# A change to a kernel

A Trainium2 kernel in raw Bass. Each change is traced through the code before it is run; then its result is given, and at the end why.

## The inputs

From the reference program:

~~~python
kernel_name = 'mk_seq_postln_d1_jaxref_r8_e10f01'
~~~

The reference program's inputs, by name, type and shape:

~~~text
L0_attn_x: float32 [8, 512, 128]
L0_attn_Wq: float32 [128, 128]
L0_attn_bq: float32 [128]
L0_attn_Wk: float32 [128, 128]
L0_attn_bk: float32 [128]
L0_attn_Wv: float32 [128, 128]
L0_attn_bv: float32 [128]
L0_attn_Wo: float32 [128, 128]
L0_attn_bo: float32 [128]
L0_attn_phase_modulators: float32 [16, 16]
L0_attn_interference_weights: float32 [16]
L0_ffn_index_b: int32 [256]
L0_ffn_index_t: int32 [256]
L0_ffn_sw1: float32 [64, 128]
L0_ffn_sb1: float32 [64]
L0_ffn_sw2: float32 [64, 128]
L0_ffn_sb2: float32 [64]
L0_ffn_sw3: float32 [128, 64]
L0_ffn_sb3: float32 [128]
L0_ffn_s_ln_g: float32 [64]
L0_ffn_s_ln_b: float32 [64]
L0_ffn_sg_w: float32 [1, 128]
L0_ffn_sg_b: float32 [1]
L0_ffn_eg_w: float32 [8, 128]
L0_ffn_eg_b: float32 [8]
L0_ffn_exp_bias: float32 [8]
L0_ffn_ew1: float32 [8, 64, 128]
L0_ffn_eb1: float32 [8, 64]
L0_ffn_ew2: float32 [8, 64, 128]
L0_ffn_eb2: float32 [8, 64]
L0_ffn_ew3: float32 [8, 128, 64]
L0_ffn_eb3: float32 [8, 128]
L0_ffn_sel_ln_g: float32 [64]
L0_ffn_sel_ln_b: float32 [64]
~~~

## The kernel

This version passes the check below. Parts that the changes do not touch are left out, as marked.

~~~python
from contextlib import ExitStack
import numpy as np
import concourse.bass as bass
from concourse import mybir
ALU = mybir.AluOpType
ACT = mybir.ActivationFunctionType
AX = mybir.AxisListType
F32 = mybir.dt.float32
F32R = mybir.dt.float32r
I32 = mybir.dt.int32
P = 128
B, S, E = 8, 512, 128
H, D = 16, 8
W = 16
HID = 64
EXPERTS = 8
M = 256
NB = 4
NG = B // NB
T = S // P
GT = NB * T
NT = B * T
UNITS = NG * H
L = 32
SCALE = float(1.0 / np.sqrt(D))
EPS = 1e-5
MAGIC = float(1.5 * 2 ** 23)
TWO_PI_PARTS = (6.28125, 0.0019350051879882812, 3.019916050561733e-07)
RSQRT_MAGIC = float(0x5f3759df)
NEWTON_STEPS = 3
SLOTS = 3
W_GROUPS = [(0, 3), (3, 3), (6, 3), (9, 3), (12, 2), (14, 2)]
NWG = len(W_GROUPS)
FIRST_OF = {w0: g for g, (w0, n) in enumerate(W_GROUPS)}
LAST_OF = {w0 + n - 1: g for g, (w0, n) in enumerate(W_GROUPS)}
SLOT_OF = {w: w - w0 for w0, n in W_GROUPS for w in range(w0, w0 + n)}
R_S = 3 * D
R_AUG = R_S + 2
HIGH_BITS = -4096
PREP_LINKS = 6
A = D + 1
VPAD = (SLOTS - 1) * A
LOOP_TILES, LOOP_CHUNKS = 2, GT // 2
TAIL_TILES, TAIL_CHUNKS = 4, GT // 4
KERR = 2.7e-18 * 1e6
COS_ONE = 2.0 ** -12 / KERR * 0.99
E_LOADS = 16 * 11
MOE_DONE = 7
FF_STEPS = {1: 1, 5: 2, 8: 3, 12: 4, 17: 5, 20: 6, 24: 7}
FF_EXP_STEP = 14
def postln_kernel(nc, a):
    with ExitStack() as ctx:
        def sb(name, shape, dt=F32):
            return ctx.enter_context(nc.sbuf_tensor(name, shape, dt))
        def sem(name):
            return ctx.enter_context(nc.semaphore(name))
# ... lines 57 to 77 left out
        w_head = sb("w_head", [P, 2, 3, L])
# ... lines 79 to 91 left out
        class Chunk:
            def __init__(self, name, tiles, at=None):
                self.k, self.name, self.at = tiles, name, at
                self.xr = self.buffer("xr", E)
# ... lines 96 to 108 left out
            def buffer(self, field, n):
                if self.at is None:
                    view = sb(f"{self.name}_{field}", [P, self.k * n])[:]
                else:
                    view = self.at[:, 0:self.k * n]
                    self.at = self.at[:, self.k * n:]
                return view.rearrange("p (k n) -> p k n", k=self.k)
# ... lines 116 to 118 left out
        CHUNK_SIZE = TAIL_TILES * 8 * E
# ... lines 120 to 123 left out
        def scratch(n):
            taken[0] += n
            return flat_s[:, taken[0] - n:taken[0]]
        MT = M // P
        EC = EXPERTS * HID // P
        moe = Chunk("moe", 2 * MT, scratch(2 * MT * 8 * E))
        ew = scratch(3 * EC * P).rearrange("p (i c d) -> p i c d", i=3, c=EC)
        ew_t = scratch((3 * EC + 1) * P).rearrange("p (c d) -> p c d", d=P)
        eb12 = scratch(2 * EXPERTS * HID).rearrange("p (i n) -> p i n", i=2)
        hx = scratch(2 * MT * EXPERTS * HID).rearrange("p (i j n) -> p i j n", i=2, j=MT)
        zx = scratch(MT * (EC + 1) * P).rearrange("p (j c n) -> p j c n", j=MT, c=EC + 1)
        zx_t = scratch(MT * (EC + 1) * P).rearrange("p (j c n) -> p j c n", j=MT, c=EC + 1)
        G = 1 + EXPERTS
        gate_rows = scratch(P)
        gate_t = scratch(G)
        gate_b = scratch(G + EXPERTS)
        gates = scratch(MT * G).rearrange("p (j g) -> p j g", j=MT)
        biased = scratch(MT * EXPERTS).rearrange("p (j g) -> p j g", j=MT)
        chosen = scratch(MT * EXPERTS).rearrange("p (j g) -> p j g", j=MT)
        best = scratch(MT).rearrange("p (j o) -> p j o", o=1)
        pair = scratch(MT * 2).rearrange("p (j g) -> p j g", j=MT)
        order = sb("order", [P, EXPERTS])
        index = sb("index", [P, 3, MT], I32)
        flag = sb("flag", [P, 1], I32)
        x_sq = sb("x_sq", [P, NT + 1])
        bound = probs[:, 1, 4 * W * H:]
        ones = bound[:, 0:P]
        w_sq = bound[:, P:3 * P]
        b_rows = bound[:, 3 * P:5 * P].rearrange("p (i e) -> p i e", i=2)
        by_head = bound[:, 5 * P:5 * P + 2 * H].rearrange("p (i h) -> p i h", i=2)
        x_squares = probs[:, 0, 0:NT * E].rearrange("p (j e) -> p j e", e=E)
        wave = [probs[:, i // 4, (i % 4) * NB * S:(i % 4 + 1) * NB * S].rearrange("p (b k) -> p b k", b=NB) for i in range(8)]
        cos_small = sb("cos_small", [P, 3, NB])
        psum = ctx.enter_context(nc.psum_tensor("psum", [P, 8, S], F32))
        prep = psum[:, 0:4, :]
        o_ps = [psum[:, 4, :], psum[:, 5, :]]
        ot_ps = psum[:, 6, :].rearrange("p (j l) -> p j l", l=L)
        misc = psum[:, 7, :]
        names = ("x_loaded x2_loaded sw3_zeroed w_loaded ffw_loaded pm_loaded xg_loaded masks_zeroed b_zeroed masks_ready low_step xn_stored m_ready "
                 "i_loaded i_ready e_loaded e_zeroed ew_turned ew_ready gathered scattered m_pe m_dve m_act "
                 "b2_loaded x_squared r_ready r_max ones_ready w_summed bound_chain flag_ready "
                 "c_free c_staged c_proj c_qkv c_vturned c_v c_scores c_angle c_cos c_max c_exp c_sum c_turned "
                 "c_copied c_out c_tile c_chain "
                 "c2_step cos_done x_turned x_copied staged proj_done qkv_ready scores_done max_done mrow_done "
                 "qa_ready st_done st_copied exp_done pv_done o_copied ot_done rz_done norm_done comb_done prep_chain chain "
                 "ffw_turned ffw_ready xr_loaded xb_ready cs_ready x1_ready x1_stored y2_ready out_stored "
                 "ff_pe1 ff_pe2 ff_pe3 ff_pe4 ff_pe6 ff_pe7 ff_dve1 ff_dve3 ff_dve4 ff_dve5 ff_dve6 ff_exp "
                 "x1b_ready").split()
        s = {n: sem(n) for n in names}
        x_dram = a["L0_attn_x"].rearrange("b (t p) e -> p (b t) e", p=P)
        out_dram = a["out"].rearrange("b (t p) e -> p (b t) e", p=P)
        x1_dram = a["x1"].rearrange("(j p) e -> p j e", p=P)
        def on_all(ap, n):
            return ap.rearrange("(o n) -> o n", o=1).broadcast_to([P, n])
        def chunk_of(c):
            return tail_chunks[c], LOOP_CHUNKS + c, GT + c * TAIL_TILES
        def one_way(eng):
            eng.wait_ge(s["flag_ready"], 1)
            return eng.value_load(flag[0:1, 0:1], min_val=0, max_val=1)
        class Linked:
            def __init__(self, dve, chain, base):
                self.dve, self.chain, self.base, self.n = dve, chain, base, 0
            def __call__(self, ins):
                self.n += 1
                ins.then_inc(self.chain, 1)
                self.dve.wait_ge(self.chain, self.base + self.n)
        C_WAVE = 12
        C_TILE = 1 + W * C_WAVE
        C_UNIT = T * C_TILE
        def cos_pe(pe):
            with pe.Fori(0, UNITS) as u:
                pe.wait_ge(s["c_staged"], u + 1)
                pe.wait_ge(s["c_free"], u + 1)
                pe.wait_ge(s["xg_loaded"], u // H * 16 + 16)
                for i in range(3):
                    for b in range(NB):
                        last = nc.tensor.matmul(prep[L * b:L * b + L, i, :], w_head[:, 0, i, :],
                                                x_group[:, b * S:(b + 1) * S], start=True, stop=True)
                last.then_inc(s["c_proj"], 1)
                pe.wait_ge(s["c_qkv"], u + 1)
                for qt in range(T):
                    last = nc.tensor.transpose(prep[:, 3, qt * P:(qt + 1) * P], v_t[:, qt * P:(qt + 1) * P], ident[:])
                last.then_inc(s["c_vturned"], 1)
                pe.wait_ge(s["c_v"], u + 1)
                for qt in range(T):
                    n1 = u * T + (qt + 1)
                    for b in range(NB):
                        last = nc.tensor.matmul(prep[:, b, :], q_t[L * b:L * b + D, qt * P:(qt + 1) * P],
                                                k_t[L * b:L * b + D, :], start=True, stop=True)
                    last.then_inc(s["c_scores"], 1)
                    pe.wait_ge(s["c_sum"], n1)
                    for b in range(NB):
                        for kt in range(T):
                            last = nc.tensor.transpose(psum[:, 4 + b, kt * P:(kt + 1) * P],
                                                       wave[4][:, b, kt * P:(kt + 1) * P], ident[:])
                    last.then_inc(s["c_turned"], 1)
                    pe.wait_ge(s["c_copied"], n1)
                    for b in range(NB):
                        for kt in range(T):
                            last = nc.tensor.matmul(prep[:, 0, b * D:(b + 1) * D], wave[5][:, b, kt * P:(kt + 1) * P],
                                                    v_pad[:, 0, b * T + kt, VPAD:VPAD + D], start=(kt == 0), stop=(kt == T - 1))
                    last.then_inc(s["c_out"], 1)
                    pe.wait_ge(s["c_tile"], n1)
        def cos_act(act):
            with act.Fori(0, UNITS) as u:
                for qt in range(T):
                    with act.Fori(0, W) as w:
                        t1 = (u * T + qt) * W + w + 1
                        act.wait_ge(s["c_angle"], t1)
                        nc.scalar.activation(wave[2], wave[1], ACT.Sin, bias=half_pi[:, 0:1], scale=-1.0).then_inc(s["c_cos"], 1)
                        act.wait_ge(s["c_max"], t1)
                        for b in range(NB):
                            last = nc.scalar.activation(wave[3][:, b, :], wave[2][:, b, :], ACT.Exp, bias=cos_small[:, 0, b:b + 1],
                                                        accum_out=cos_small[:, 1, b:b + 1])
                        last.then_inc(s["c_exp"], 1)
        def cos_dve(dve):
            with dve.Fori(0, UNITS) as u:
                dve.wait_ge(s["c_proj"], u + 1)
                nc.vector.tensor_scalar(v_t[:], prep[:, 2, :], b_head[:, 0, 2:3], None, ALU.add)
                nc.vector.tensor_scalar(q_t[:], prep[:, 0, :], b_head[:, 0, 0:1], SCALE, ALU.add, ALU.mult)
                nc.vector.tensor_scalar(k_t[:], prep[:, 1, :], b_head[:, 0, 1:2], None, ALU.add).then_inc(s["c_qkv"], 1)
                dve.wait_ge(s["c_vturned"], u + 1)
                nc.vector.tensor_copy(v_pad[:, 0, :, VPAD:VPAD + A].rearrange("p (b t) e -> p t b e", b=NB),
                                      prep[:, 3, :].rearrange("p (t b l) -> p t b l", t=T, b=NB)[:, :, :, 0:A]).then_inc(s["c_v"], 1)
                for qt in range(T):
                    n1 = u * T + (qt + 1)
                    base = u * C_UNIT + qt * C_TILE
                    dve.wait_ge(s["c_scores"], n1)
                    nc.vector.memset(wave[4], 0.0)
                    with dve.Fori(0, W) as w:
                        link = Linked(dve, s["c_chain"], base + w * C_WAVE)
                        t1 = (u * T + qt) * W + w + 1
                        link(nc.vector.tensor_scalar(wave[0], prep, c2_head[:, 0, bass.ds(w, 1)], None, ALU.mult))
                        link(nc.vector.scalar_tensor_tensor(out=wave[1], in0=wave[0], scalar=KERR, in1=wave[0],
                                                            op0=ALU.mult, op1=ALU.mult))
                        link(nc.vector.tensor_scalar(wave[2], wave[1], float(1 / (2 * np.pi)), MAGIC, ALU.mult, ALU.add))
                        link(nc.vector.tensor_scalar(wave[2], wave[2], MAGIC, None, ALU.subtract))
                        for part in TWO_PI_PARTS:
                            link(nc.vector.scalar_tensor_tensor(out=wave[1], in0=wave[2], scalar=-part, in1=wave[1],
                                                                op0=ALU.mult, op1=ALU.add))
                        link(nc.vector.scalar_tensor_tensor(out=wave[1], in0=wave[1], scalar=-1.0, in1=wave[1],
                                                            op0=ALU.mult, op1=ALU.max))
                        nc.vector.tensor_scalar(wave[1], wave[1], float(np.pi), None, ALU.min).then_inc(s["c_angle"], 1)
                        dve.wait_ge(s["c_cos"], t1)
                        link(nc.vector.tensor_tensor(wave[2], wave[2], wave[0], ALU.mult))
                        nc.vector.tensor_reduce(cos_small[:, 0, :], wave[2], AX.X, ALU.max, negate=True).then_inc(s["c_max"], 1)
                        dve.wait_ge(s["c_exp"], t1)
                        link(nc.vector.reciprocal(cos_small[:, 2, :], cos_small[:, 1, :]))
                        link(nc.vector.tensor_scalar(cos_small[:, 2, :], cos_small[:, 2, :], iw[:, bass.ds(w, 1)], None, ALU.mult))
                        for b in range(NB):
                            last = nc.vector.scalar_tensor_tensor(out=wave[4][:, b, :], in0=wave[3][:, b, :],
                                                                  scalar=cos_small[:, 2, b:b + 1], in1=wave[4][:, b, :],
                                                                  op0=ALU.mult, op1=ALU.add)
                        link(last)
                        assert link.n == C_WAVE, link.n
                    nc.vector.tensor_copy(cos_small[:, 2, 0:1], cos_small[:, 1, 0:1]).then_inc(s["c_sum"], 1)
                    dve.wait_ge(s["c_turned"], n1)
                    nc.vector.tensor_copy(wave[5], psum[:, 4:8, :]).then_inc(s["c_copied"], 1)
                    dve.wait_ge(s["c_out"], n1)
                    g, h = u // H, u % H
                    nc.vector.tensor_copy(
                        comb[:, bass.ds(g * GT + qt, NB, T), bass.ds(h * D, D)],
                        prep[:, 0, 0:NB * D].rearrange("p (b d) -> p b d", d=D)).then_inc(s["c_tile"], 1)
                nc.vector.tensor_copy(cos_small[:, 2, 0:1], cos_small[:, 1, 0:1]).then_inc(s["comb_done"], 1)
                nc.vector.tensor_copy(cos_small[:, 2, 0:1], cos_small[:, 1, 0:1]).then_inc(s["c_free"], 1)
        block = ctx.enter_context(nc.Block())
        @block.sync
        def _(sp):
            sp.dma_start(x_rows[:, 0:GT, :], x_dram[:, 0:GT, :]).then_inc(s["x_loaded"], 16)
            sp.dma_start(x_rows[:, GT:NT, :], x_dram[:, GT:NT, :]).then_inc(s["x2_loaded"], 16)
            for i, name in enumerate(("L0_attn_bq", "L0_attn_bk")):
                sp.dma_start(b_rows[:, i, :], on_all(a[name], E)).then_inc(s["b2_loaded"], 16)
            for i, name in enumerate(("L0_ffn_index_b", "L0_ffn_index_t")):
                sp.dma_start(index[:, i, :], a[name].rearrange("(j p) -> p j", p=P), allow_slow_non_contiguous=True) \
                    .then_inc(s["i_loaded"], 16)
            sp.wait_ge(s["sw3_zeroed"], 1)
            for dst, name in ((w_o[:], "L0_attn_Wo"), (sw12[0:HID, :], "L0_ffn_sw1"), (sw12[HID:P, :], "L0_ffn_sw2"),
                              (sw3[:, 0, 0, :], "L0_ffn_sw3"), (sw3[:, 1, 1, :], "L0_ffn_sw3")):
                sp.dma_start(dst, a[name]).then_inc(s["ffw_loaded"], 16)
            for i, at, name, n in ((BO, 0, "L0_attn_bo", E), (SB12, 0, "L0_ffn_sb1", HID), (SB12, HID, "L0_ffn_sb2", HID),
                                   (SB3, 0, "L0_ffn_sb3", E), (LN_S, 0, "L0_ffn_s_ln_g", HID), (LN_S, HID, "L0_ffn_s_ln_b", HID),
                                   (LN_X, 0, "L0_ffn_sel_ln_g", HID), (LN_X, HID, "L0_ffn_sel_ln_b", HID)):
                sp.dma_start(rows[:, i, at:at + n], on_all(a[name], n)).then_inc(s["ffw_loaded"], 16)
            sp.wait_ge(s["x_copied"], NT // 4)
            sp.dma_start(a["x_next"], x_next).then_inc(s["xn_stored"], 16)
            sp.wait_ge(s["xn_stored"], 16)
            fast = one_way(sp)
            with sp.If(fast == 1):
                sp.wait_ge(s["proj_done"], H)
                sp.dma_start(x_group[:], a["x_next"]).then_inc(s["xg_loaded"], 16)
            with sp.Else():
                sp.wait_ge(s["c_proj"], H)
                sp.dma_start(x_group[:], a["x_next"]).then_inc(s["xg_loaded"], 16)
            with sp.Fori(0, LOOP_CHUNKS) as k:
                tile = bass.ds(k * LOOP_TILES, LOOP_TILES)
                sp.dma_start(loop_chunk.xr, x_dram[:, tile, :]).then_inc(s["xr_loaded"], 16)
                sp.wait_ge(s["x1_ready"], k + 1)
                sp.dma_start(x1_dram[:, tile, :], loop_chunk.x1).then_inc(s["x1_stored"], 16)
                sp.wait_ge(s["y2_ready"], k + 2)
                sp.dma_start(out_dram[:, tile, :], loop_chunk.y).then_inc(s["out_stored"], 16)
            sp.wait_ge(s["comb_done"], UNITS)
            for c in range(TAIL_CHUNKS):
                ch, k, t0 = chunk_of(c)
                sp.dma_start(ch.xr, x_dram[:, t0:t0 + ch.k, :]).then_inc(s["xr_loaded"], 16)
            for c in range(TAIL_CHUNKS):
                ch, k, t0 = chunk_of(c)
                sp.wait_ge(s["x1_ready"], k + 1)
                sp.dma_start(x1_dram[:, t0:t0 + ch.k, :], ch.x1).then_inc(s["x1_stored"], 16)
            for c in range(TAIL_CHUNKS):
                ch, k, t0 = chunk_of(c)
                sp.wait_ge(s["y2_ready"], k + 2)
                sp.dma_start(out_dram[:, t0:t0 + ch.k, :], ch.y).then_inc(s["out_stored"], 16)
            sp.wait_ge(s["x1_stored"], 16 * (1 + LOOP_CHUNKS + TAIL_CHUNKS))
            sp.wait_ge(s["out_stored"], 16 * (1 + LOOP_CHUNKS + TAIL_CHUNKS))
        @block.gpsimd
        def _(pool):
            nc.gpsimd.memset(ident[:], 0.0).then_inc(s["masks_zeroed"], 1)
            nc.gpsimd.memset(w_head[:], 0.0).then_inc(s["masks_zeroed"], 1)
            pool.wait_ge(s["masks_zeroed"], 2)
            nc.gpsimd.affine_select(out=ident[:], in_=ident[:], compare_op=ALU.not_equal, fill=1.0, base=0,
                                    pattern=[[-1, P]], channel_multiplier=1).then_inc(s["masks_ready"], 1)
            def stage(n, p, done=s["staged"]):
                h = n % H
                for part in range(3):
                    m = 2 if part else 3
                    nc.gpsimd.tensor_copy(w_head[:, p, 0:m, part * D:(part + 1) * D], w_qkv[:, 0:m, bass.ds(h * D, D)])
                nc.gpsimd.tensor_copy(b_head[:, p, :], b_qkv[:, :, bass.ds(h, 1)])
                nc.gpsimd.tensor_copy(c2_head[:, p, :], c2[:, :, bass.ds(h, 1)]).then_inc(done, 1)
            def add_rows(ch, k, loaded):
                pool.wait_ge(s["xr_loaded"], loaded)
                nc.gpsimd.tensor_tensor(ch.xb, ch.xr, rows[:, BO:BO + 1, :].broadcast_to([P, ch.k, E]), ALU.add) \
                    .then_inc(s["xb_ready"], 1)
            def add_sb3(ch, k):
                pool.wait_ge(s["x1_ready"], k + 1)
                nc.gpsimd.tensor_tensor(ch.x1b, ch.x1, rows[:, SB3:SB3 + 1, :].broadcast_to([P, ch.k, E]), ALU.add) \
                    .then_inc(s["x1b_ready"], 1)
            pool.wait_ge(s["w_loaded"], 16 * 31)
            pool.wait_ge(s["c2_step"], 7)
            stage(0, 0)
            pool.wait_ge(s["r_ready"], 1)
            nc.gpsimd.partition_all_reduce(x_sq[:, NT:NT + 1], x_sq[:, NT:NT + 1], P, bass.bass_isa.ReduceOp.max) \
                .then_inc(s["r_max"], 1)
            fast = one_way(pool)
            with pool.If(fast == 1):
                for g in range(NG):
                    if g == 1:
                        pool.wait_ge(s["ffw_loaded"], 16 * 13)
                        pool.wait_ge(s["comb_done"], H)
                    with pool.Fori(g * H // 2, (g + 1) * H // 2) as i:
                        for half in range(2):
                            pool.wait_ge(s["exp_done"], (i * 2 + half) * W + 1)
                            if g == 1 and half == 0:
                                k = i - H // 2
                                nc.gpsimd.tensor_copy(comb_chunk[:], comb[:, bass.ds(k * LOOP_TILES, LOOP_TILES), :]) \
                                    .then_inc(s["cs_ready"], 1)
                            stage(i * 2 + half + 1, 1 - half)
                            if g == 1 and half == 0:
                                add_rows(loop_chunk, k, k * 16 + 16)
                                add_sb3(loop_chunk, k)
            with pool.Else():
                with pool.Fori(0, UNITS) as u:
                    pool.wait_ge(s["c_free"], u + 1)
                    stage(u, 0, s["c_staged"])
                pool.wait_ge(s["ffw_loaded"], 16 * 13)
                with pool.Fori(0, LOOP_CHUNKS) as k:
                    pool.wait_ge(s["c_free"], UNITS + 1)
                    pool.wait_ge(s["y2_ready"], k + 1)
                    nc.gpsimd.tensor_copy(comb_chunk[:], comb[:, bass.ds(k * LOOP_TILES, LOOP_TILES), :]) \
                        .then_inc(s["cs_ready"], 1)
                    add_rows(loop_chunk, k, k * 16 + 16)
                    add_sb3(loop_chunk, k)
            pool.wait_ge(s["xr_loaded"], 16 * (LOOP_CHUNKS + TAIL_CHUNKS))
            for c in range(TAIL_CHUNKS):
                add_rows(*chunk_of(c)[:2], 16 * (LOOP_CHUNKS + TAIL_CHUNKS))
            for c in range(TAIL_CHUNKS):
                add_sb3(*chunk_of(c)[:2])
            pool.wait_ge(s["i_ready"], 1)
            pool.wait_ge(s["x1_stored"], 16 * (1 + LOOP_CHUNKS + TAIL_CHUNKS))
            for j in range(MT):
                pool.indirect_dma_start(moe.x1[:, j, :], None, a["x1"], bass.IndirectOffsetOnAxis(index[:, 2, j:j + 1], 0)) \
                    .then_inc(s["gathered"], 16)
            pool.wait_ge(s["m_dve"], MOE_DONE)
            pool.wait_ge(s["out_stored"], 16 * (1 + LOOP_CHUNKS + TAIL_CHUNKS))
            for j in range(MT):
                pool.indirect_dma_start(a["out"].rearrange("b t e -> (b t) e"), bass.IndirectOffsetOnAxis(index[:, 2, j:j + 1], 0),
                                        moe.y[:, j, :], None).then_inc(s["scattered"], 16)
            pool.wait_ge(s["scattered"], 16 * MT)
        @block.scalar
        def _(act):
            act.dma_start(pm[:, 0, :], on_all(a["L0_attn_phase_modulators"].rearrange("w h -> (w h)"), W * H)) \
                .then_inc(s["pm_loaded"], 16)
            act.dma_start(iw[:], on_all(a["L0_attn_interference_weights"], W)).then_inc(s["pm_loaded"], 16)
            for i, name in enumerate(("L0_attn_Wq", "L0_attn_Wk", "L0_attn_Wv")):
                act.dma_start(w_qkv[:, i, :], a[name]).then_inc(s["w_loaded"], 16)
            act.wait_ge(s["b_zeroed"], 2)
            for i, name in enumerate(("L0_attn_bq", "L0_attn_bk", "L0_attn_bv")):
                for b in range(NB):
                    for part in range(1 if i == 2 else 3):
                        r0 = L * b + D * part
                        act.dma_start(b_qkv[r0:r0 + D, i, :], a[name].rearrange("(h d) -> d h", d=D),
                                      allow_slow_non_contiguous=True).then_inc(s["w_loaded"], 16)
            act.wait_ge(s["c2_step"], 6)
            nc.scalar.activation(pm[:, 3, :], pm[:, 2, :], ACT.Sin, bias=half_pi[:, 0:1], scale=-1.0).then_inc(s["cos_done"], 1)
            act.preload_act_table(ACT.Exp)
            act.wait_ge(s["x_loaded"], 16)
            act.wait_ge(s["x2_loaded"], 16)
            for j in range(NT):
                last = nc.scalar.activation(x_squares[:, j, :], x_rows[:, j, :], ACT.Square, accum_out=x_sq[:, j:j + 1])
            last.then_inc(s["x_squared"], 1)
            act.wait_ge(s["x_squared"], 1)
            def exp_of_h(ch, k):
                act.wait_ge(s["ff_dve4"], k + 1)
                nc.scalar.activation(ch.e, ch.h[:, :, 0:HID], ACT.Exp, scale=-1.0).then_inc(s["ff_exp"], 1)
            fast = one_way(act)
            with act.If(fast == 1):
                for g in range(NG):
                    with act.Fori(g * H // 2, (g + 1) * H // 2) as i:
                        for p in range(2):
                            u = i * 2 + p
                            act.wait_ge(s["st_copied"], u * T + T)
                            act.wait_ge(s["staged"], u + 1)
                            for w in range(W):
                                if g == 1 and p * W + w == FF_EXP_STEP:
                                    exp_of_h(loop_chunk, i - H // 2)
# ... lines 448 to 473 left out
        def in_parts(link, which, done):
            for i, src, dst in which:
                last = nc.vector.tensor_scalar(high[:, i, :].bitcast(I32), src[:].bitcast(I32), HIGH_BITS, None, ALU.bitwise_and)
            link(last)
            for i, src, dst in which:
                last = nc.vector.tensor_scalar(high[:, i, :], high[:, i, :], low_rows[:, i, 1:2], None, ALU.mult)
            link(last)
            for i, src, dst in which:
                last = nc.vector.scalar_tensor_tensor(out=dst[:], in0=src[:], scalar=low_rows[:, i, 0:1], in1=high[:, i, :],
                                                      op0=ALU.mult, op1=ALU.add)
            last.then_inc(done, 1)
        def prep_pe(pe, step, n, p, group, first=False):
            def banks(j):
                return psum[:, 4:8, :] if first and j % 2 else prep
            if step == 1:
                pe.wait_ge(s["staged"], n + 1)
                if not first:
                    pe.wait_ge(s["st_copied"], n * T)
                if not first:
                    pe.wait_ge(s["xg_loaded"], group * 16 + 16)
# ... lines 494 to 515 left out
            if 4 + T <= step < 4 + 2 * T:
# ... lines 517 to 519 left out
                else:
                    pe.wait_ge(s["st_copied"], n * T + (kt - 1 if first else kt))
                for b in range(NB):
                    last = nc.tensor.matmul(banks(kt)[:, b, :], k_s[L * b:L * b + R_AUG, kt * P:(kt + 1) * P],
                                            q_s[L * b:L * b + R_AUG, :], start=True, stop=True)
                last.then_inc(s["st_done"], 1)
        def prep_dve(dve, step, n, p, first=False):
            def banks(j):
                return psum[:, 4:8, :] if first and j % 2 else prep
            if step == 1:
                dve.wait_ge(s["proj_done"], n + 1)
                link = Linked(dve, s["prep_chain"], n * PREP_LINKS)
                nc.vector.tensor_scalar(v_t[:], prep[:, 2, :], b_head[:, p, 2:3], None, ALU.add)
                nc.vector.tensor_scalar(q_t[:], prep[:, 0, :], b_head[:, p, 0:1], SCALE, ALU.add, ALU.mult)
                link(nc.vector.tensor_scalar(k_t[:], prep[:, 1, :], b_head[:, p, 1:2], None, ALU.add))
                in_parts(link, ((0, q_t, q_s), (1, k_t, k_s)), s["qkv_ready"])
            if 2 <= step < 2 + T:
                qt = step - 2
                dve.wait_ge(s["scores_done"], n * T + (qt + 1))
                nc.vector.tensor_reduce(m_pad[:, qt, :].rearrange("p (b l) -> p b l", l=L)[:, :, R_S:R_S + 1],
                                        banks(qt), AX.X, ALU.max, negate=True).then_inc(s["max_done"], 1)
                if qt == T - 1:
                    dve.wait_ge(s["max_done"], n * T + T)
                    cols = m_pad[:].rearrange("p t (b l) -> p t b l", l=L)
                    nc.vector.tensor_copy(cols[:, :, :, R_S + 1], cols[:, :, :, R_S]).then_inc(s["m_ready"], 1)
            if step == 2 + T:
                dve.wait_ge(s["mrow_done"], n + 1)
                nc.vector.tensor_copy(v_pad[:, p, :, VPAD:VPAD + A].rearrange("p (b t) e -> p t b e", b=NB),
                                      prep[:, 1, :].rearrange("p (t b l) -> p t b l", t=T, b=NB)[:, :, :, 0:A])
                link = Linked(dve, s["prep_chain"], n * PREP_LINKS + PREP_LINKS // 2)
                link(nc.vector.tensor_tensor(q_t[:], prep[:, 0, :], q_t[:], ALU.add))
                in_parts(link, ((0, q_t, q_s),), s["qa_ready"])
            if 4 + T <= step < 4 + 2 * T:
                kt = step - 4 - T
                dve.wait_ge(s["st_done"], n * T + (kt + 1))
                nc.vector.tensor_copy(s_t[:, p, kt * NB * S:(kt + 1) * NB * S],
                                      banks(kt).rearrange("p b q -> p (b q)")).then_inc(s["st_copied"], 1)
        def tile_of(bank, j, n=E):
            return bank[:, j * E:j * E + n]
        def ff_pe(pe, stage, ch, k, bank, source=None):
            if stage == 1:
                for j in range(ch.k):
# ... lines 562 to 589 left out
        def silu_times(link, ch):
            nc.vector.tensor_tensor(ch.u, ch.h[:, :, 0:HID], ch.h[:, :, HID:E], ALU.mult)
            link(nc.vector.tensor_scalar(ch.e, ch.e, 1.0, None, ALU.add))
            link(nc.vector.reciprocal(ch.e, ch.e))
            link(nc.vector.tensor_tensor(ch.u, ch.u, ch.e, ALU.mult))
        def normalised(link, ch, src, n, dst, done=None, tiles=None):
            for j in range(tiles or ch.k):
                last = nc.vector.bn_stats(ch.stats[:, j, :], src[:, j, :])
# ... lines 598 to 602 left out
            link(nc.vector.tensor_tensor(var, sq_e, sq_o, ALU.add))
            nc.vector.tensor_scalar(ch.mean, ch.mean, 0.5, None, ALU.mult)
            nc.vector.tensor_scalar(var, var, 1.0 / n, EPS, ALU.mult, ALU.add)
            link(nc.vector.scalar_tensor_tensor(out=y, in0=t, scalar=0.25, in1=t, op0=ALU.mult, op1=ALU.mult))
            link(nc.vector.tensor_tensor(var, var, y, ALU.add))
            link(nc.vector.tensor_scalar(t.bitcast(I32), var.bitcast(I32), 1, None, ALU.logical_shift_right))
            link(nc.vector.tensor_scalar(y.bitcast(I32), t.bitcast(I32), -1.0, RSQRT_MAGIC, ALU.mult, ALU.add))
            for _ in range(NEWTON_STEPS):
# ... lines 611 to 613 left out
            for j in range(tiles or ch.k):
                last = nc.vector.tensor_scalar(dst[:, j, :], src[:, j, :], ch.mean[:, j, :], ch.rstd[:, j, :],
                                               ALU.subtract, ALU.mult)
            if done is not None:
                last.then_inc(done, 1)
            else:
# ... lines 620 to 657 left out
        CHUNK_LINKS = 2 * LINKS_2 + LINKS_5
        STAGES = (1, 2, 3, 4, 5, 6, 7)
        def tail_bank(stage, c):
            return psum[:, 4 * (stage % 2) + c, :]
        def experts_weights_pe(pe):
            pe.wait_ge(s["e_loaded"], E_LOADS)
            for i in range(3):
                for c in range(EC):
                    nc.tensor.transpose(tile_of(psum[:, 4 + i, :], c), ew[:, i, c, :], ident[:])
            nc.tensor.transpose(psum[:, 7, 0:G], gate_rows[0:G, :], ident[0:G, 0:G]).then_inc(s["ew_turned"], 1)
        def experts_weights_dve(dve):
            dve.wait_ge(s["ew_turned"], 1)
            for i in range(3):
                nc.vector.tensor_copy(ew_t[:, i * EC:(i + 1) * EC, :].rearrange("p c d -> p (c d)"), psum[:, 4 + i, :])
            nc.vector.tensor_copy(gate_t, psum[:, 7, 0:G]).then_inc(s["ew_ready"], 1)
# ... lines 673 to 703 left out
        def experts_dve(dve, link):
            def wide(ap, n):
                return ap.broadcast_to([P, MT, n])
            def two(bank):
                return bank[:, 0:MT * E].rearrange("p (j e) -> p j e", e=E)
            def by_expert(ap):
                return ap.rearrange("p j (e h) -> p j e h", h=HID)
# ... lines 711 to 721 left out
            dve.wait_ge(s["m_act"], 1)
            link(nc.vector.tensor_scalar(gates, gates, 1.0, None, ALU.add))
            link(nc.vector.reciprocal(gates, gates))
            scores = gates[:, :, 1:G]
# ... lines 726 to 781 left out
        def _(pe):
            def turn_x(g):
                pe.wait_ge(s["x_loaded" if g == 0 else "x2_loaded"], 16)
                for q in range(4):
                    n = g * 4 + q
                    if q >= 2:
                        pe.wait_ge(s["x_copied"], n - 1)
                    for j in range(4):
                        last = nc.tensor.transpose(psum[:, 4 + q % 2, j * P:(j + 1) * P], x_rows[:, n * 4 + j, :], ident[:])
                    last.then_inc(s["x_turned"], 1)
# ... lines 792 to 796 left out
            for step in range(W):
                prep_pe(pe, step, 0, 0, 0, first=True)
            pe.wait_ge(s["st_copied"], T)
            turn_x(1)
            pe.wait_ge(s["ffw_loaded"], 16 * 13)
# ... lines 802 to 812 left out
                            def turn_products(wg):
                                n1 = u * NWG + (wg + 1)
                                pe.wait_ge(s["o_copied"], n1 + 2)
                                pe.wait_ge(s["norm_done"], n1)
                                for qt in range(T):
                                    last = nc.tensor.transpose(psum[:, 6, qt * P:(qt + 1) * P],
                                                               o_sb[:, wg % 2, qt * P:(qt + 1) * P], ident[:])
                                last.then_inc(s["ot_done"], 1)
# ... lines 821 to 861 left out
        @block.vector
        def _(dve):
            nc.vector.memset(b_qkv[:, 0, :], 0.0).then_inc(s["b_zeroed"], 1)
            nc.vector.memset(b_qkv[:, 1:3, :], 1.0).then_inc(s["b_zeroed"], 1)
            nc.vector.memset(sw3[:], 0.0).then_inc(s["sw3_zeroed"], 1)
            nc.vector.memset(half_pi[:], float(np.pi / 2))
            nc.vector.memset(m_pad[:], 0.0).then_inc(s["xg_loaded"], 16)
            nc.vector.memset(v_pad[:], 0.0)
            nc.vector.memset(r_z[:], 0.0).then_inc(s["pv_done"], 2)
            nc.vector.memset(o_sb[:, 0, 0:1], 0.0).then_inc(s["norm_done"], 1)
            nc.vector.memset(loop_chunk.nt, 0.0).then_inc(s["y2_ready"], 1)
            nc.vector.memset(cos_small[:], 0.0).then_inc(s["c_free"], 1)
            nc.vector.memset(loop_chunk.rstd, 0.0).then_inc(s["x1_stored"], 16)
            nc.vector.memset(loop_chunk.mean, 0.0).then_inc(s["out_stored"], 16)
            for e in range(EXPERTS):
                nc.vector.memset(order[:, e:e + 1], float(EXPERTS - e))
            dve.wait_ge(s["i_loaded"], 32)
            nc.vector.scalar_tensor_tensor(out=index[:, 2, :], in0=index[:, 0, :], scalar=float(S), in1=index[:, 1, :],
                                           op0=ALU.mult, op1=ALU.add).then_inc(s["i_ready"], 1)
            dve.wait_ge(s["masks_ready"], 1)
            link = Linked(dve, s["low_step"], 0)
            by_batch = ident[:].rearrange("p (b l) -> p b l", l=L)
            nc.vector.tensor_reduce(low_rows[:, 0, 0:1], by_batch[:, :, 2 * D:3 * D], AX.XY, ALU.add)
            nc.vector.tensor_reduce(low_rows[:, 0, 1:2], by_batch[:, :, R_S + 1:R_S + 2], AX.XY, ALU.add)
            link(nc.vector.tensor_reduce(low_rows[:, 1, 0:1], by_batch[:, :, D:2 * D], AX.XY, ALU.add))
            link(nc.vector.tensor_tensor(low_rows[:, 0, 0:1], low_rows[:, 0, 0:1], low_rows[:, 0, 1:2], ALU.add))
            link(nc.vector.tensor_scalar(low_rows[:, :, 1:2], low_rows[:, :, 0:1], -2.0, 1.0, ALU.mult, ALU.add))
            dve.wait_ge(s["pm_loaded"], 32)
            nc.vector.tensor_scalar(iw[:], iw[:], 1.0 / W, None, ALU.mult)
            nc.vector.tensor_scalar(pm[:, 1, :], pm[:, 0, :], float(1 / (2 * np.pi)), MAGIC, ALU.mult, ALU.add).then_inc(s["c2_step"], 1)
            dve.wait_ge(s["c2_step"], 1)
            nc.vector.tensor_scalar(pm[:, 1, :], pm[:, 1, :], MAGIC, None, ALU.subtract).then_inc(s["c2_step"], 1)
            dve.wait_ge(s["c2_step"], 2)
            for i, part in enumerate(TWO_PI_PARTS):
                nc.vector.scalar_tensor_tensor(out=pm[:, 0, :], in0=pm[:, 1, :], scalar=-part, in1=pm[:, 0, :],
                                               op0=ALU.mult, op1=ALU.add).then_inc(s["c2_step"], 1)
                dve.wait_ge(s["c2_step"], 3 + i)
            nc.vector.scalar_tensor_tensor(out=pm[:, 2, :], in0=pm[:, 0, :], scalar=-1.0, in1=pm[:, 0, :],
                                           op0=ALU.mult, op1=ALU.max).then_inc(s["c2_step"], 1)
            dve.wait_ge(s["cos_done"], 1)
            nc.vector.tensor_tensor(c2[:].rearrange("p w h -> p (w h)"), pm[:, 3, :], pm[:, 3, :], ALU.mult).then_inc(s["c2_step"], 1)
            def copy_x(g):
                for q in range(4):
                    dve.wait_ge(s["x_turned"], g * 4 + q + 1)
                    nc.vector.tensor_copy((x_group[:], x_next)[g][:, q * S:(q + 1) * S], psum[:, 4 + q % 2, :]).then_inc(s["x_copied"], 1)
            link = Linked(dve, s["bound_chain"], 0)
            nc.vector.memset(ones, 1.0)
            dve.wait_ge(s["w_loaded"], 16 * 31)
            w_qk = w_qkv[:, 0:2, :].rearrange("p i e -> p (i e)")
            nc.vector.tensor_tensor(w_sq, w_qk, w_qk, ALU.mult).then_inc(s["ones_ready"], 1)
            copy_x(0)
            dve.wait_ge(s["x_squared"], 1)
            nc.vector.tensor_reduce(x_sq[:, NT:NT + 1], x_sq[:, 0:NT], AX.X, ALU.max).then_inc(s["r_ready"], 1)
            dve.wait_ge(s["b2_loaded"], 32)
            link(nc.vector.tensor_tensor(b_rows, b_rows, b_rows, ALU.mult))
            dve.wait_ge(s["r_max"], 1)
            dve.wait_ge(s["w_summed"], 1)
            link(nc.vector.scalar_tensor_tensor(out=w_sq.rearrange("p (i e) -> p i e", i=2),
                                                in0=psum[:, 7, 0:2 * E].rearrange("p (i e) -> p i e", i=2),
                                                scalar=x_sq[:, NT:NT + 1], in1=b_rows, op0=ALU.mult, op1=ALU.add))
            link(nc.vector.tensor_reduce(by_head, w_sq.rearrange("p (i h d) -> p i h d", i=2, d=D), AX.X, ALU.add))
            link(nc.vector.tensor_tensor(by_head[:, 0, :], by_head[:, 0, :], by_head[:, 1, :], ALU.mult))
            link(nc.vector.tensor_reduce(by_head[:, 1, 0:1], by_head[:, 0, :], AX.X, ALU.max))
            nc.vector.tensor_scalar(flag[:], by_head[:, 1, 0:1], COS_ONE / (4 * SCALE * SCALE), None, ALU.is_le) \
                .then_inc(s["flag_ready"], 1)
            for step in range(W):
                prep_dve(dve, step, 0, 0, first=True)
            copy_x(1)
            dve.wait_ge(s["x_copied"], 8)
            nc.vector.memset(psum[:, 4:6, :], 0.0).then_inc(s["o_copied"], 2)
            dve.wait_ge(s["xn_stored"], 16)
            dve.wait_ge(s["ffw_turned"], 1)
            nc.vector.tensor_copy(sw12_t[:], psum[:, 7, 0:P])
            nc.vector.tensor_copy(sw3_t[:].rearrange("p a n -> p (a n)"), psum[:, 7, P:3 * P]).then_inc(s["ffw_ready"], 1)
            fast = one_way(dve)
            with dve.If(fast == 1):
                for g in range(NG):
                    with dve.Fori(g * H // 2, (g + 1) * H // 2) as i:
                        link = Linked(dve, s["chain"], (i - H // 2) * CHUNK_LINKS)
                        for p in range(2):
                            u = i * 2 + p
                            def weigh(wg):
                                w0, n = W_GROUPS[wg]
                                n1 = u * NWG + (wg + 1)
                                dve.wait_ge(s["ot_done"], n1)
                                ot = ot_ps[:, :, 0:n * A].rearrange("p j (r e) -> p j r e", e=A)
                                rz = r_z[:, 0:GT * n].rearrange("p (j r) -> p j r", r=n)
                                nc.vector.reciprocal(rz, ot[:, :, :, D]).then_inc(s["rz_done"], 1)
                                dve.wait_ge(s["rz_done"], n1 * 2 - 1)
                                nc.vector.tensor_tensor(rz, rz, iw[:, w0:w0 + n].rearrange("p (o r) -> p o r", o=1)
                                                        .broadcast_to([P, GT, n]), ALU.mult).then_inc(s["rz_done"], 1)
                                dve.wait_ge(s["rz_done"], n1 * 2)
                                nc.vector.tensor_tensor(
                                    weighted[:, w0:w0 + n, :].rearrange("p r (j d) -> p j r d", d=D), ot[:, :, :, 0:D],
                                    rz.rearrange("p j (r o) -> p j r o", o=1).broadcast_to([P, GT, n, D]),
                                    ALU.mult).then_inc(s["norm_done"], 1)
                            for w in range(W):
                                if w in LAST_OF:
                                    wg = LAST_OF[w]
                                    dve.wait_ge(s["pv_done"], u * W + (w + 3))
                                    nc.vector.tensor_copy(o_sb[:, wg % 2, :], o_ps[wg % 2]).then_inc(s["o_copied"], 1)
                                prep_dve(dve, w, u + 1, 1 - p)
                                if w in FIRST_OF and w > 0:
                                    weigh(FIRST_OF[w] - 1)
                                m = p * W + w
                                if g == 1 and m in FF_STEPS:
                                    ff_dve(dve, FF_STEPS[m], loop_chunk, i - H // 2, misc, link)
                            weigh(NWG - 1)
                            dve.wait_ge(s["norm_done"], u * NWG + (NWG + 1))
                            nc.vector.tensor_reduce(
                                comb[:, bass.ds(g * GT, GT), bass.ds((u - g * H) * D, D)].rearrange("p (b t) e -> p t b e", b=NB),
                                weighted[:].rearrange("p w (t b d) -> p t b d w", t=T, b=NB), AX.X, ALU.add) \
                                .then_inc(s["comb_done"], 1)
                        if g == 1:
                            assert link.n == CHUNK_LINKS, (link.n, CHUNK_LINKS)
            with dve.Else():
                cos_dve(dve)
                with dve.Fori(0, LOOP_CHUNKS) as k:
                    link = Linked(dve, s["chain"], k * CHUNK_LINKS)
                    for stage in STAGES:
                        ff_dve(dve, stage, loop_chunk, k, misc, link)
            link = Linked(dve, s["chain"], LOOP_CHUNKS * CHUNK_LINKS)
            nc.vector.memset(zx, 0.0)
            nc.vector.memset(ew_t[:, 3 * EC, :], 0.0).then_inc(s["e_zeroed"], 1)
            for stage in STAGES:
                if stage == 3:
                    experts_weights_dve(dve)
# ... lines 989 to 992 left out
_INS = ['L0_attn_x', 'L0_attn_Wq', 'L0_attn_bq', 'L0_attn_Wk', 'L0_attn_bk', 'L0_attn_Wv', 'L0_attn_bv', 'L0_attn_Wo',
# ... lines 994 to 997 left out
_OUT = (8, 512, 128)
def kernel(**inputs):
# ... lines 1000 to 1005 left out
    for name in _INS:
        x = _np.ascontiguousarray(inputs[name])
        arrays[f"in_{name}_dram"] = x
        args[name] = nc.dram_tensor(f"in_{name}_dram", x.shape, _mybir.dt.from_np(x.dtype), kind="ExternalInput").ap()
    args["x1"] = nc.dram_tensor("x1_dram", (4096, 128), _mybir.dt.float32, kind="Internal").ap()
    args["x_next"] = nc.dram_tensor("x_next_dram", (128, 2048), _mybir.dt.float32, kind="Internal").ap()
    args["out"] = nc.dram_tensor("out_0_dram", _OUT, _mybir.dt.float32, kind="ExternalOutput").ap()
# ... lines 1013 to 1016 left out
~~~

## The check

Each version is built for the chip and then run in the instruction-level simulator with its race detector on. The run must end, and the outputs must be finite and agree with the reference within bounds. A version can fail by a data race, a semaphore race, a deadlock, NaN or inf, wrong values, a read of memory that it has not written, or a refusal by the build. The simulator fills memory that was never written with NaN and refuses most reads of bytes that still belong to an earlier tile.

## Change 1, to the kernel above

~~~diff
--- before.py
+++ after.py
@@ -188,7 +188,7 @@
                 ins.then_inc(self.chain, 1)
                 self.dve.wait_ge(self.chain, self.base + self.n)
         C_WAVE = 12
-        C_TILE = 1 + W * C_WAVE
+        C_TILE = W * C_WAVE
         C_UNIT = T * C_TILE
         def cos_pe(pe):
             with pe.Fori(0, UNITS) as u:
@@ -284,8 +284,9 @@
                     nc.vector.tensor_copy(
                         comb[:, bass.ds(g * GT + qt, NB, T), bass.ds(h * D, D)],
                         prep[:, 0, 0:NB * D].rearrange("p (b d) -> p b d", d=D)).then_inc(s["c_tile"], 1)
+                dve.wait_ge(s["c_tile"], u * T + T)
                 nc.vector.tensor_copy(cos_small[:, 2, 0:1], cos_small[:, 1, 0:1]).then_inc(s["comb_done"], 1)
-                nc.vector.tensor_copy(cos_small[:, 2, 0:1], cos_small[:, 1, 0:1]).then_inc(s["c_free"], 1)
+                nc.vector.tensor_copy(cos_small[:, 2, 1:2], cos_small[:, 1, 1:2]).then_inc(s["c_free"], 1)
         block = ctx.enter_context(nc.Block())
         @block.sync
         def _(sp):
@@ -381,6 +382,7 @@
                                 add_rows(loop_chunk, k, k * 16 + 16)
                                 add_sb3(loop_chunk, k)
             with pool.Else():
+                pool.wait_ge(s["st_copied"], T)
                 with pool.Fori(0, UNITS) as u:
                     pool.wait_ge(s["c_free"], u + 1)
                     stage(u, 0, s["c_staged"])
@@ -922,7 +924,7 @@
             link(nc.vector.tensor_reduce(by_head, w_sq.rearrange("p (i h d) -> p i h d", i=2, d=D), AX.X, ALU.add))
             link(nc.vector.tensor_tensor(by_head[:, 0, :], by_head[:, 0, :], by_head[:, 1, :], ALU.mult))
             link(nc.vector.tensor_reduce(by_head[:, 1, 0:1], by_head[:, 0, :], AX.X, ALU.max))
-            nc.vector.tensor_scalar(flag[:], by_head[:, 1, 0:1], COS_ONE / (4 * SCALE * SCALE), None, ALU.is_le) \
+            nc.vector.tensor_scalar(flag[:], by_head[:, 1, 0:1], COS_ONE / (4 * SCALE * SCALE), None, ALU.is_gt) \
                 .then_inc(s["flag_ready"], 1)
             for step in range(W):
                 prep_dve(dve, step, 0, 0, first=True)
~~~

### Trace

1. Hunks in order:
 - `C_TILE = W * C_WAVE`: the base of each `c_chain` wait goes from 193 to 192 per tile.
 - `dve.wait_ge(s["c_tile"], u * T + T)` is added before the `comb_done` copy.
 - The `c_free` copy moves to column 1 of `cos_small`.
 - Pool waits `st_copied` for `T` before the slow path's `stage` loop.
 - The `flag` comparison goes from `is_le` to `is_gt`.

2. Which branch runs? Links per wave: four up to the MAGIC subtract, three for `TWO_PI_PARTS`, one max, one product, reciprocal, weight, last accumulate, so 12. The memset of `wave[4]` is not linked, so a tile adds 192. With base 193, tile 1 would wait for 194 after only 193 increments and hang. The passing version therefore took the fast branch, so its flag was 1. With `is_gt` on the same operands the flag is 0, and every engine that loads it takes Else. The slow path becomes live.

3. Does `c_chain` now fit? Unit 0, tile 0, w=0: waits 1 to 12; w=15: 181 to 192. Tile 1 begins at 193. Unit 1 begins at 768. Unit 31, tile 3 ends at 24576, the total of increments. Closed by `link.n == C_WAVE`.

4. Can pool's `stage(0, 0, c_staged)` overwrite `w_head` or `b_head` while the opening prep reads them? `c_free` is already 1 from the memset of `cos_small`, so it orders nothing for u=0. The added `st_copied` wait does: DVE's fourth copy follows `st_done`, which PE signals after its projection, and follows DVE's own `b_head` reads. DVE makes these copies before branching and without `c_staged`, so no cycle arises. For u=1 pool needs `c_free` 2, incremented at the end of unit 0.

5. PSUM. PE's first slow projection into banks 0–3 follows its printed `pe.wait_ge(s["st_copied"], T)`. Bank 3 is rewritten by V transposes after `c_qkv`, read by DVE before `c_v`, then overwritten by scores after `c_v`. Banks 4–7 are written after `c_sum` and read before `c_copied`. The product goes into bank 0 after `c_copied`, when all score reads are over. Next scores wait `c_tile`: 1 on the first tile, 65 for unit 16 tile 0, 128 on the last. The four output groups run one after another on disjoint columns, so a later `start=True` clears bits but not finished data, as the Trainium skill's PSUM page states.

6. SBUF waves. Sin reads `wave[1]` after `c_angle`; DVE touches `wave[2]` after `c_cos`; Exp reads it after `c_max`; DVE uses `wave[3]` and the sums after `c_exp`. At the next wave `wave[3]` is rewritten only after a new `c_max`, behind the linked accumulate. `wave[4]` is cleared after PE's `c_turned`; `wave[5]` is rewritten after the former tile's `c_out`. The earlier `bound` and `x_squares` views of `probs` were finished behind `w_summed`, `x_squared` and DVE's own completed chain.

7. Do the ending copies collide? The `comb_done` copy writes `cos_small[:,2,0:1]`, already written by the `c_sum` copy; `c_turned` depends on `c_sum`, so that write has landed. The `c_free` copy now writes another column, last written by linked weighting. Its source `cos_small[:,1,1:2]` came from ACT behind `c_exp`. All four `comb` writes are complete through the new `c_tile` wait: 4, then 68 at u=16, 128 at u=31.

8. `x_group`: SP waits `c_proj` 16, so unit 15's projections have read it; PE unit 16 waits `xg_loaded` 32. The first 16 comes from DVE's memset, and the DMA cannot supply it early, being behind 16 projections.

9. Are values the same? `cos(KERR*s*s)*s` is formed, the softmax is weighted by `iw` and multiplied by V. The angle passed to Sin lies within ±pi/2. The flag had certified cosine near one, so both paths agree. `bass.ds(g * GT + qt, NB, T)` names tile `b*T+qt` for every batch; heads advance by `u % H`.

10. Following chunks: `c_free` reaches 1+32=33, the value pool awaits. `y2_ready` starts at 1, and each k waits k+1 before replacing `comb_chunk`. SP's tail loads wait `comb_done` 32. The Else arms of PE and ACT, and parts of `ff_pe` and `ff_dve`, are left out.

11. Forecast: pass. The riskiest access is pool's restaging of `w_head` at u=0, closed by `pool.wait_ge(s["st_copied"], T)`; next is the `comb` read, closed by `comb_done` and `c_free`. The residual risk is the left-out Else arms.

Verdict before the run: it passes the check (chance of passing: 77 in 100).

### Result

The version passed the check.

## Why change 1 passed

A near version failed with a data race:

~~~text
RaceCondition: Single-core race (core 0)
WRITE(w_head) without proper synchronization with prior op READ(w_head) which is PE instruction #21, but this WRITE is only synchronized with PE instructions through #17.
Prior Instruction I-977 :  PE Matmult out=[dt.float32@psum_set+393216:[[4096, 32], [1, 512]]] in=[dt.float32@x_group_set+1536:[[2048, 128], [1, 512]], dt.float32@w_head_set:[[192, 128], [1, 32]]] start_tensor_calc=True stop_tensor_calc=True tile_size=(128, 32) tile_position=(0, 96) 
Current Instruction I-319 :  PL TensorCopy out=[dt.float32@w_head_set:[[192, 128], [32, 3], [1, 8]]] in=[dt.float32@w_qkv_set:R[Pool_tmp_326][[384, 128], [128, 3], [1, 8]]] 
~~~

From that version to this one:

~~~diff
--- before.py
+++ after.py
@@ -189,5 +189,5 @@
                 self.dve.wait_ge(self.chain, self.base + self.n)
         C_WAVE = 12
-        C_TILE = 1 + W * C_WAVE
+        C_TILE = W * C_WAVE
         C_UNIT = T * C_TILE
         def cos_pe(pe):
@@ -285,6 +285,7 @@
                         comb[:, bass.ds(g * GT + qt, NB, T), bass.ds(h * D, D)],
                         prep[:, 0, 0:NB * D].rearrange("p (b d) -> p b d", d=D)).then_inc(s["c_tile"], 1)
+                dve.wait_ge(s["c_tile"], u * T + T)
                 nc.vector.tensor_copy(cos_small[:, 2, 0:1], cos_small[:, 1, 0:1]).then_inc(s["comb_done"], 1)
-                nc.vector.tensor_copy(cos_small[:, 2, 0:1], cos_small[:, 1, 0:1]).then_inc(s["c_free"], 1)
+                nc.vector.tensor_copy(cos_small[:, 2, 1:2], cos_small[:, 1, 1:2]).then_inc(s["c_free"], 1)
         block = ctx.enter_context(nc.Block())
         @block.sync
@@ -382,4 +383,5 @@
                                 add_sb3(loop_chunk, k)
             with pool.Else():
+                pool.wait_ge(s["st_copied"], T)
                 with pool.Fori(0, UNITS) as u:
                     pool.wait_ge(s["c_free"], u + 1)
~~~

The flag compare `ALU.is_gt` sends the engines down Else. There Pool's first `stage(u, 0, s["c_staged"])` rewrites half 0 of `w_head`, which PE's opening prep also reads. `c_free` is already 1 from the `cos_small` memset and `flag_ready` comes before the prep loop, so neither orders that write.

`pool.wait_ge(s["st_copied"], T)` does. DVE's fourth `st_copied` follows `st_done`, which PE raises after its projections; the Trainium skill's tensor page has matmuls complete in program order.

The near version lacks this wait, and its message names the pair: Pool TensorCopy I-319 writing `w_head` against PE Matmult I-977 at tile_position (0, 96). PE instruction #21 is not covered; Pool is synchronized only through #17. That I-319 is the u = 0 staging is likely, since u = 0's slow matmuls wait for `c_staged`. The rule, that a rewrite by another engine must be synchronized with the earlier read, is in the message.

In the kernel before the change the flag led, by inference, to the fast branch, where staging waits for `exp_done` and first fills half 1. The other edits between the two versions were not separately run: base 193 would, by the code, wait for 194 with 193 increments.

On a chip. No chip run of this version is shown, and a pass in the simulator leaves that open.

The trace in hindsight. The forecast was right. Step 4 decided it: it saw that `c_free` at 1 orders nothing for u = 0 and closed the `w_head` rewrite with the added wait, the very pair the near run names. Recounted: 12 links per wave, 192 per tile, 24576 in all; `c_tile` 4, 68, 128; `c_free` 33. Two details of the trace are off, without effect on the forecast: step 5 has the slow projection write banks 0–3, but `for i in range(3)` writes banks 0–2 and the V transposes write bank 3; and step 3's 768 is unit 1's base, so its first wait is 769. The pass settles, for the simulator, the left-out Else arms of PE and ACT and parts of `ff_pe` and `ff_dve`, which step 10 left open. Step 2's claim that the earlier kernel took the fast branch is an inference from the hang that base 193 would cause.

To carry over. When a flipped condition makes another branch live, check whether its first write to a buffer shared with the opening code waits for those readers, since a semaphore pre-set to 1 ahead of those reads orders none of them on the first trip.
